# Pooling matmuls that take two key rows at a time, half-tile weight folding, and single mask and output buffers

A Trainium2 kernel in raw Bass, reviewed for correctness before it was run.

## The reference

~~~python
import numpy as np
import jax
import jax.numpy as jnp
def _softmax(x, axis=-1):
    return jax.nn.softmax(x, axis=axis)
def _gelu(x):
    return jax.nn.gelu(x, approximate=True)
def _silu(x):
    return jax.nn.silu(x)
def _sigmoid(x):
    return jax.nn.sigmoid(x)
def _layernorm(x, axis=-1, eps=1e-05):
    m = jnp.mean(x, axis=axis, keepdims=True)
    v = jnp.var(x, axis=axis, keepdims=True)
    return (x - m) / jnp.sqrt(v + eps)
def _scatter_add(tgt, idx, src, axis=0):
    return tgt.at[idx].add(src)
def _segment_sum(src, seg, n):
    return jax.ops.segment_sum(src, seg, n)
kernel_name = 'mk_rec_standalone_d1_rec_r8_ef249e'
def setup_inputs(seed: int=0):
    np.random.seed(seed)
    _w = jnp.asarray
    def _rec_inputs():
        import jax
        import jax.numpy as jnp
        _rk = jax.random.key(seed)
        r_q = -9.80646e-05 + 1.00041 * jax.random.normal(jax.random.fold_in(_rk, 1), (2048, 128), jnp.float32)
        r_k = -9.97791e-05 + 0.999858 * jax.random.normal(jax.random.fold_in(_rk, 2), (2048, 200, 128), jnp.float32)
        r_mask = jax.random.randint(jax.random.fold_in(_rk, 3), (2048, 200), 0, 2, jnp.int32)
        return (r_q, r_k, r_mask)
    r_q, r_k, r_mask = _rec_inputs()
    def _L0_rec_setup():
        import jax, jax.numpy as jnp
        import numpy as np
        B, L, D, H = (512, 200, 128, 64)
        NEG = -1000000000.0
        key = jax.random.key(seed)
        ks = jax.random.split(key, 6)
        q = jax.random.normal(ks[0], (B, D), dtype=jnp.float32)
        k = jax.random.normal(ks[1], (B, L, D), dtype=jnp.float32)
        mask = jax.random.randint(ks[2], (B, L), 0, 2, dtype=jnp.int32)
        W1 = jax.random.normal(ks[3], (4 * D, H), dtype=jnp.float32) * (1.0 / np.sqrt(4 * D))
        b1 = jnp.zeros((H,), dtype=jnp.float32)
        alpha = jnp.full((1,), 0.25, dtype=jnp.float32)
        W2 = jax.random.normal(ks[4], (H, 1), dtype=jnp.float32) * (1.0 / np.sqrt(H))
        b2 = jnp.zeros((1,), dtype=jnp.float32)
        return {'q': q, 'k': k, 'mask': mask, 'W1': W1, 'b1': b1, 'alpha': alpha, 'W2': W2, 'b2': b2}
    _L0_rec_all = _L0_rec_setup()
    _L0_rec_in = {k: v for k, v in _L0_rec_all.items() if k in ('W1', 'b1', 'alpha', 'W2', 'b2')}
    del _L0_rec_all
    return {'r_q': r_q, 'r_k': r_k, 'r_mask': r_mask, 'L0_rec_W1': _L0_rec_in['W1'], 'L0_rec_b1': _L0_rec_in['b1'], 'L0_rec_alpha': _L0_rec_in['alpha'], 'L0_rec_W2': _L0_rec_in['W2'], 'L0_rec_b2': _L0_rec_in['b2']}
def reference(r_q, r_k, r_mask, L0_rec_W1, L0_rec_b1, L0_rec_alpha, L0_rec_W2, L0_rec_b2):
    import jax
    import jax.numpy as jnp
    def _L0_rec_ref(q, k, mask, W1, b1, alpha, W2, b2):
        import jax, jax.numpy as jnp
        import numpy as np
        B, L, D, H = (512, 200, 128, 64)
        NEG = -1000000000.0
        qe = jnp.broadcast_to(q[:, None, :], k.shape)
        feat = jnp.concatenate([qe, k, qe - k, qe * k], axis=-1)
        h = feat @ W1 + b1
        h = jnp.where(h >= 0, h, alpha[0] * h)
        a = (h @ W2 + b2)[..., 0]
        a = jnp.where(mask == 0, jnp.float32(NEG), a)
        w = jax.nn.softmax(a, axis=-1)
        return jnp.einsum('bl,bld->bd', w, k)
    y = _L0_rec_ref(r_q, r_k, r_mask, L0_rec_W1, L0_rec_b1, L0_rec_alpha, L0_rec_W2, L0_rec_b2)
    return y
_drawn_inputs = setup_inputs
def setup_inputs(seed=0):
    import zlib
    import numpy as np
    out = dict(_drawn_inputs(seed))
    spreads = {'L0_rec_b1': (0.0, 0.275)}
    factors = {}
    for name, (base, spread) in spreads.items():
        noise = np.random.default_rng([zlib.crc32(name.encode()), seed]).standard_normal(out[name].shape)
        drawn = base * np.exp(spread * noise) if base else spread * noise
        out[name] = jnp.asarray(drawn.astype(out[name].dtype))
    for name, factor in factors.items():
        out[name] = (out[name] * factor).astype(out[name].dtype)
    return out
~~~

## The kernel before

This version passed the check below.

~~~python
import math
from contextlib import ExitStack
import concourse.bass as bass
from concourse import mybir
F32 = mybir.dt.float32
I32 = mybir.dt.int32
ALU = mybir.AluOpType
ACT = mybir.ActivationFunctionType
AX_X = mybir.AxisListType.X
P = 128
B, L, D, H = 2048, 200, 128, 64
SUB = 16
KP = P // SUB
J = L // KP
TILES = B // SUB
GT = 4
GROUPS = TILES // GT
SLOTS = 10
LAG = 6
AHEAD = SLOTS - LAG - 1
STEPS = TILES + LAG + 2
QUADS = 4
QP = P // QUADS
HALF_Q = QP // 2
BQ = SUB // QUADS
CD = D // QP
HALVES = 2
PAIRS = 4
TBUF = 3
ABUF = 3
CUTS = [0, 12, J]
PIECES = len(CUTS) - 1
LOAD_CUT = [0, 9, 18, J]
LOADS = len(LOAD_CUT) - 1
LANES = 4
HEAD_J = 12
HSETS = 3
BLOCK = 256
BLOCK_AT = 65
STEP_LEN = 392
NEG = -1000000000.0
def ge(eng, sem, value):
    if value > 0:
        eng.wait_ge(sem, value)
def attention_pooling(nc, r_q, r_k, r_mask, W1, b1, alpha, W2, b2, out):
    k_tiles = r_k.rearrange("(n b) (i j) d -> n (b i) (j d)", b=SUB, i=KP)
    mask_rows = r_mask.rearrange("(g s c w) l -> g c s w l", s=GT, c=QUADS, w=BQ)
    out_rows = out.rearrange("(g s c w) d -> g c s w d", s=GT, c=QUADS, w=BQ)
    q_rows = r_q.rearrange("(t y a w) d -> a y t (w d)", y=QP, a=QUADS, w=BQ)
    w1_rows = W1.rearrange("(f x) h -> x f h", x=QP)
    probs_dram = nc.dram_tensor("probs_scratch", [2, P, L], F32, kind="Internal").ap()
    probs_tiles = probs_dram.rearrange("x (c h s w) (i j) -> x h s c (w i) j", c=QUADS, h=2, s=GT, i=KP)[:, 0]
    with ExitStack() as ctx:
        def sb(name, shape, dt=F32):
            return ctx.enter_context(nc.sbuf_tensor(name, shape, dt))
        def ps(name, shape):
            return ctx.enter_context(nc.psum_tensor(name, shape, F32))
        def sem(name):
            return ctx.enter_context(nc.semaphore(name))
        keys = sb("keys", [P, SLOTS, J * D])
        keysT = sb("keysT", [P, TBUF, J * P])
        weff = sb("weff", [P, 2, BQ, CD, H])
        act = sb("act", [P, ABUF, QUADS, L])
        masks = sb("masks", [P, 2, L], I32)
        logits = sb("logits", [P, L])
        expd = sb("expd", [P, 2, L])
        probs_k = sb("probs_k", [P, 2, GT, J])
        pool_w = sb("pool_w", [P, 2, J, SUB])
        parts = sb("parts", [P, GT, D])
        pooled = sb("pooled", [P, 2, D])
        neg_max = sb("neg_max", [P, 1])
        exp_sum = sb("exp_sum", [P, 2])
        inv_sum = sb("inv_sum", [P, 2])
        own_b = sb("own_b", [P, SUB])
        quad_b = sb("quad_b", [P, SUB])
        place = sb("place", [P, GT, P])
        neg = sb("neg", [P, 1])
        nshift = sb("nshift", [P, GROUPS])
        qX = sb("qX", [P, TILES, BQ, CD])
        wk = sb("wk", [P, CD, H])
        al = sb("al", [P, 1])
        al1 = sb("al1", [P, 1])
        sgn2 = sb("sgn2", [P, 1])
        sgn = sb("sgn", [P, 1])
        wp = sb("wp", [P, CD, H])
        b1s = sb("b1s", [P, 1])
        b1c = sb("b1c", [P, 1])
        b2c = sb("b2c", [P, 1])
        w2c = sb("w2c", [P, 1])
        w2win = sb("w2win", [P, 2 * HALF_Q - 2])
        biast = sb("biast", [P, TILES, HALVES, QUADS])
        hP = ps("hP", [P, 6, 512])
        scoreP = ps("scoreP", [P, 512])
        poolP = ps("poolP", [P, 512])
        keys_in = [[sem(f"keys_in{y}_{x}") for x in range(LOADS)] for y in range(LANES)]
        block_begun = sem("block_begun")
        head_done = sem("head_done")
        mask_in = [sem(f"mask_in{x}") for x in range(2)]
        q_in = sem("q_in")
        w1_in = sem("w1_in")
        params_in = sem("params_in")
        consts_base = sem("consts_base")
        consts_done = sem("consts_done")
        zeroed = sem("zeroed")
        fold = sem("fold")
        qx_done = sem("qx_done")
        bias_mm = sem("bias_mm")
        bias_done = sem("bias_done")
        shift_mm = sem("shift_mm")
        keysT_done = sem("keysT_done")
        weffq_done = sem("weffq_done")
        weff_done = sem("weff_done")
        main_done = sem("main_done")
        t_done = sem("t_done")
        act_done = sem("act_done")
        score_done = sem("score_done")
        logits_ready = sem("logits_ready")
        scores_read = sem("scores_read")
        max_done = sem("max_done")
        exp_done = sem("exp_done")
        inv_done = sem("inv_done")
        probs_out = sem("probs_out")
        probs_in = [sem(f"probs_in{x}") for x in range(2 * GT)]
        poolw_done = sem("poolw_done")
        part_done = sem("part_done")
        parts_done = sem("parts_done")
        pooled_done = sem("pooled_done")
        pooled_moved = sem("pooled_moved")
        out_done = [sem(f"out_done{x}") for x in range(2)]
        w1 = act[:].rearrange("p k a l -> p (k a l)")[:, 0:4 * CD * H].rearrange("p (f c h) -> p f c h", f=4, c=CD)
        bias = keysT[:, 2, 0:TILES * HALVES * QUADS].rearrange("p (n k a) -> p n k a", k=HALVES, a=QUADS)
        wq = pool_w[:, 0, :, :].rearrange("p j b -> p (j b)")[:, 0:CD * H].rearrange("p (c h) -> p c h", c=CD)
        q_sb = keys[:, SLOTS - 1, 0:B // P * D]
        begun = []
        block = ctx.enter_context(nc.Block())
        @block.tensor
        def _(pe):
            t_ = nc.tensor
            waits, sent, blocks, step = 0, BLOCK_AT, 0, (0, 0)
            def wait(sem, value):
                nonlocal waits
                if value > 0:
                    pe.wait_ge(sem, value)
                    waits += 1
            def matmul(*args, **flags):
                nonlocal waits, sent
                sent += waits // 2 + 4
                waits = 0
                return t_.matmul(*args, **flags)
            def in_new_block():
                nonlocal blocks
                new = sent // BLOCK > blocks
                blocks = sent // BLOCK
                if new and GT <= step[0] < TILES:
                    begun.append(step[0] + (sent - step[1]) / STEP_LEN)
                    return True
                return False
            def pair_block(p, c):
                n, k, pair = p // PAIRS, p // 2 % 2, p % 2
                kT = keysT[:, n % TBUF, :].rearrange("p (j c y) -> p j c y", j=J, c=CD)
                for a in (2 * pair, 2 * pair + 1):
                    for r in range(2):
                        w = 2 * k + r
                        mm = matmul(hP[H * r:H * r + H, 2 * (p % HSETS) + a % 2, 0:L],
                                       weff[QP * a:QP * a + QP, n % 2, w, c, :],
                                       kT[QP * a:QP * a + QP, :, c, KP * w:KP * w + KP],
                                       start=(c == 0), stop=(c == CD - 1))
                        if r == 0 and a % 2 == 0 and in_new_block():
                            mm.then_inc(block_begun, 1)
                return mm
            def first_layer(p):
                begins = p < PAIRS * TILES
                if begins:
                    if p % PAIRS == 0:
                        wait(keysT_done, PIECES * (p // PAIRS + 1))
                        wait(weff_done, p // PAIRS + 1)
                    wait(act_done, p - HSETS + 1)
                for c in range(CD // 2):
                    if p > 0:
                        mm = pair_block(p - 1, c + CD // 2)
                        if c == CD // 2 - 1:
                            mm.then_inc(main_done, 1)
                    if begins:
                        pair_block(p, c)
            def second_layer(n, k):
                wait(act_done, PAIRS * n + 2 * k + 2)
                if n == 0 and k == 0:
                    wait(fold, 11)
                if n % GT == 0 and k == 0:
                    wait(scores_read, n // GT)
                t = HALVES * (n % GT) + k
                for a in range(QUADS):
                    mm = matmul(scoreP[QP * a:QP * a + HALF_Q, 0:L],
                                   w2win[:, HALF_Q - 2 - 2 * t:2 * HALF_Q - 2 - 2 * t],
                                   act[:, (HALVES * n + k) % ABUF, a, :], start=(t == 0), stop=(t == HALVES * GT - 1))
                    if a == 0 and in_new_block():
                        mm.then_inc(block_begun, 1)
                mm.then_inc(score_done, 1)
            def pool_keys(m, j0, j1):
                if j0 == 0:
                    wait(poolw_done, m + 1)
                    wait(parts_done, m)
                    wait(pooled_moved, m // GT)
                for j in range(j0, j1):
                    c = j % QUADS
                    mm = matmul(poolP[QP * c:QP * c + SUB, 0:D], pool_w[:, m % 2, j, :],
                                   keys[:, m % SLOTS, j * D:(j + 1) * D], start=(j < QUADS), stop=(j + QUADS >= J))
                    if c == 1 and in_new_block():
                        mm.then_inc(block_begun, 1)
                mm.then_inc(part_done if j1 == J else head_done, 1)
            def add_parts(g):
                wait(consts_done, GT)
                wait(parts_done, GT * (g + 1))
                for t in range(GT):
                    mm = matmul(poolP[:, D:2 * D], place[:, t, :], parts[:, t, :], start=(t == 0),
                                   stop=(t == GT - 1))
                mm.then_inc(pooled_done, 1)
            wait(fold, 7)
            wait(qx_done, 1)
            q_cols = qX[:].rearrange("p n (k r) c -> p r c n k", r=2)
            for c in range(CD):
                for a in range(QUADS):
                    for r in range(2):
                        mm = matmul(hP[H * r:H * r + H, a, 0:TILES * HALVES], wq[QP * a:QP * a + QP, c, :],
                                       q_cols[QP * a:QP * a + QP, r, c], start=(c == 0), stop=(c == CD - 1))
            mm.then_inc(bias_mm, 1)
            wait(fold, 10)
            wait(bias_done, QUADS)
            by_group = bias[:].rearrange("p (g s) k a -> p s k a g", s=GT)
            for s in range(GT):
                for k in range(HALVES):
                    t = HALVES * s + k
                    for a in range(QUADS):
                        mm = matmul(scoreP[QP * a:QP * a + HALF_Q, 0:GROUPS],
                                       w2win[:, HALF_Q - 2 - 2 * t:2 * HALF_Q - 2 - 2 * t], by_group[:, s, k, a, :],
                                       start=(t == 0), stop=(t == HALVES * GT - 1))
            mm.then_inc(shift_mm, 1)
            for n in range(STEPS):
                step = (n, sent)
                m = n - LAG
                late = n > LAG and m % GT == 0
                if n <= TILES:
                    first_layer(PAIRS * n)
                if n < TILES:
                    first_layer(PAIRS * n + 1)
                if 0 <= n - 1 < TILES:
                    second_layer(n - 1, 0)
                if late and m <= TILES:
                    add_parts(m // GT - 1)
                if 0 <= m < TILES and not late:
                    pool_keys(m, 0, HEAD_J)
                if n < TILES:
                    first_layer(PAIRS * n + 2)
                    first_layer(PAIRS * n + 3)
                if 0 <= n - 1 < TILES:
                    second_layer(n - 1, 1)
                if 0 <= m < TILES:
                    pool_keys(m, 0 if late else HEAD_J, J)
        @block.sync
        def _(sp):
            def load_part(n, x):
                at = slice(LOAD_CUT[x] * D, LOAD_CUT[x + 1] * D)
                sp.dma_start(keys[:, n % SLOTS, at], k_tiles[n][:, at]).then_inc(keys_in[n % LANES][x], 16)
            def load_keys(n):
                for x in range(LOADS):
                    load_part(n, x)
            def load_mask(g):
                for c in range(QUADS):
                    sp.dma_start(masks[QP * c:QP * c + HALF_Q, g % 2, :],
                                 mask_rows[g, c]).then_inc(mask_in[g % 2], 16)
            sp.dma_start(al[:], alpha.rearrange("(a b) -> a b", b=1).broadcast_to([P, 1])).then_inc(params_in, 16)
            sp.dma_start(b2c[:], b2.rearrange("(a b) -> a b", b=1).broadcast_to([P, 1])).then_inc(params_in, 16)
            for r in range(2):
                sp.dma_start(b1c[H * r:H * r + H, :], b1.rearrange("(a b) -> a b", b=1)).then_inc(params_in, 16)
                sp.dma_start(w2c[H * r:H * r + H, :], W2).then_inc(params_in, 16)
            for a in range(QUADS):
                sp.dma_start(q_sb[QP * a:QP * a + QP, :].rearrange("y (t e) -> y t e", e=BQ * D),
                             q_rows[a]).then_inc(q_in, 16)
            for a in range(QUADS):
                sp.dma_start(w1[QP * a:QP * a + QP].rearrange("x f c h -> x (f c) h"),
                             w1_rows).then_inc(w1_in, 16)
            load_keys(0)
            for n in range(1, SLOTS):
                if n > 2:
                    for x in range(LOADS):
                        sp.wait_ge(keys_in[(n - 2) % LANES][x], ((n - 2) // LANES + 1) * 16)
                if n == 3:
                    sp.wait_ge(zeroed, 1)
                    load_mask(0)
                    load_mask(1)
                if n == SLOTS - 1:
                    sp.wait_ge(qx_done, 1)
                load_keys(n)
            def first_at(place):
                return sum(at < place for at in begun)
            def write_probs(g):
                sp.wait_ge(exp_done, g + 1)
                ge(sp, poolw_done, (g - 1) * GT)
                sp.dma_start(probs_dram[g % 2], expd[:, g % 2, :]).then_inc(probs_out, 16)
            def read_probs(g):
                sp.wait_ge(probs_out, (g + 1) * 16)
                for t in range(GT):
                    sp.dma_start(probs_k[:, g % 2, t, :], probs_tiles[g % 2, t]
                                 ).then_inc(probs_in[GT * (g % 2) + t], 16)
            def write_out(g):
                sp.wait_ge(pooled_moved, g + 1)
                for c in range(QUADS):
                    sp.dma_start(out_rows[g, c], pooled[QP * c:QP * c + HALF_Q, g % 2, :]
                                 ).then_inc(out_done[g % 2], 16)
            write_at = [first_at(GT * (g + 1) + 1.05) - 1 for g in range(GROUPS)]
            mask_at = [first_at(GT * (g + 1) + 2.0) for g in range(GROUPS)]
            out_at = [first_at(GT * (g + 1) + LAG + 0.7) for g in range(GROUPS)]
            last = len(begun)
            part = SLOTS * LOADS
            for b, at in enumerate(begun):
                sp.wait_ge(block_begun, b + 1)
                for y in range(LOADS):
                    n, x = part // LOADS, part % LOADS
                    m = n - SLOTS
                    many = (math.floor(at) + AHEAD + 1) * LOADS - part > LOADS
                    early = x == 0 and m % GT > 0
                    free_at = m + LAG + 0.5 if early else m + LAG + 0.96
                    if n >= TILES or at < free_at or (y == LOADS - 1 and not many):
                        break
                    if early:
                        sp.wait_ge(head_done, m + 1 - m // GT)
                    else:
                        sp.wait_ge(part_done, m + 1)
                    load_part(n, x)
                    part += 1
                for g in range(GROUPS):
                    if write_at[g] + 1 == b:
                        read_probs(g)
                    if mask_at[g] == b and g + 2 < GROUPS:
                        sp.wait_ge(scores_read, g + 1)
                        load_mask(g + 2)
                    if out_at[g] == b:
                        write_out(g)
                    if write_at[g] == b and GT * (g + 1) < TILES:
                        write_probs(g)
            assert part == TILES * LOADS
            for g in range(GROUPS - 1):
                if out_at[g] == last and GT * (g + 1) + LAG < TILES:
                    write_out(g)
            write_probs(GROUPS - 1)
            read_probs(GROUPS - 1)
            for g in range(GROUPS):
                if out_at[g] == last and GT * (g + 1) + LAG >= TILES:
                    write_out(g)
            for x in range(2):
                sp.wait_ge(out_done[x], 16 * QUADS * (GROUPS // 2))
        @block.gpsimd
        def _(pool):
            g_ = nc.gpsimd
            def weights(n):
                ge(pool, weff_done, n)
                ge(pool, main_done, PAIRS * (n - 1))
                g_.tensor_tensor(weff[:, n % 2, :, :, :], qX[:, n, :, :].unsqueeze(3).broadcast_to([P, BQ, CD, H]),
                                 wp[:].unsqueeze(1).broadcast_to([P, BQ, CD, H]), ALU.mult
                                 ).then_inc(weffq_done, 1)
                pool.wait_ge(weffq_done, n + 1)
                g_.tensor_tensor(weff[:, n % 2, :, :, :], weff[:, n % 2, :, :, :],
                                 wk[:].unsqueeze(1).broadcast_to([P, BQ, CD, H]), ALU.add
                                 ).then_inc(weff_done, 1)
            g_.memset(own_b[:], 1.0).then_inc(consts_base, 1)
            g_.memset(quad_b[:], 0.0).then_inc(consts_base, 1)
            g_.memset(place[:], 0.0).then_inc(consts_base, 1)
            pool.wait_ge(fold, 7)
            pool.wait_ge(qx_done, 1)
            weights(0)
            pool.wait_ge(consts_base, 3)
            g_.affine_select(out=own_b[:], in_=own_b[:], compare_op=ALU.is_ge, fill=0.0, base=0,
                             pattern=[[-KP, SUB]], channel_multiplier=1).then_inc(consts_base, 1)
            pool.wait_ge(consts_base, 4)
            g_.affine_select(out=own_b[:], in_=own_b[:], compare_op=ALU.is_ge, fill=0.0, base=KP - 1,
                             pattern=[[KP, SUB]], channel_multiplier=-1).then_inc(consts_base, 1)
            for c in range(QUADS):
                pool.wait_ge(consts_base, 5 + c)
                g_.affine_select(out=quad_b[:], in_=quad_b[:], compare_op=ALU.not_equal, fill=1.0,
                                 base=-QP * c, pattern=[[-1, SUB]], channel_multiplier=1
                                 ).then_inc(consts_base, 1)
            pool.wait_ge(consts_base, 5 + QUADS)
            for t in range(GT):
                g_.tensor_copy(place[:, t, :].rearrange("p (c z) -> p c z", c=QUADS)[:, :, BQ * t:BQ * t + BQ],
                               quad_b[:].rearrange("p (c w) -> p c w", c=QUADS)).then_inc(consts_done, 1)
            for n in range(STEPS):
                if n + 1 < TILES:
                    weights(n + 1)
                m = n + 1 - LAG
                if 0 <= m < TILES:
                    g, t = m // GT, m % GT
                    pool.wait_ge(probs_in[GT * (g % 2) + t], (g // 2 + 1) * 16)
                    ge(pool, part_done, m - 1)
                    g_.tensor_tensor(pool_w[:, m % 2, :, :],
                                     probs_k[:, g % 2, t, :].unsqueeze(2).broadcast_to([P, J, SUB]),
                                     own_b[:].unsqueeze(1).broadcast_to([P, J, SUB]), ALU.mult
                                     ).then_inc(poolw_done, 1)
        @block.scalar
        def _(act_e):
            a_ = nc.scalar
            def scale_pair(p):
                if not 0 <= p < PAIRS * TILES:
                    return
                n, k, pair, h = p // PAIRS, p // 2 % 2, p % 2, p // 2
                act_e.wait_ge(main_done, p + 1)
                if pair == 0:
                    ge(act_e, score_done, h - ABUF + 1)
                for a in (2 * pair, 2 * pair + 1):
                    a_.activation(act[:, h % ABUF, a, :], hP[:, 2 * (p % HSETS) + a % 2, 0:L], ACT.Identity,
                                  bias=biast[:, n, k, a:a + 1], scale=slope).then_inc(t_done, 1)
            def fill(g):
                a_.activation(logits[:], neg[:].broadcast_to([P, L]), ACT.Identity, bias=nshift[:, g:g + 1]).then_inc(logits_ready, 1)
            act_e.wait_ge(params_in, 6 * 16)
            slope = act_e.alloc_register("slope")
            a_.reg_load(slope, al[0:1, 0:1].bitcast(I32))
            a_.preload_act_table(ACT.Exp)
            act_e.wait_ge(bias_done, QUADS + 1)
            for n in range(STEPS):
                m = n - 1 - LAG
                if 0 <= m < TILES:
                    act_e.wait_ge(part_done, m + 1)
                    ge(act_e, pooled_done, m // GT)
                    a_.activation(parts[:, m % GT, :], poolP[:, 0:D], ACT.Copy).then_inc(parts_done, 1)
                scale_pair(PAIRS * n - 1)
                scale_pair(PAIRS * n)
                if n == 0:
                    act_e.wait_ge(fold, 11)
                    fill(0)
                if m % GT == GT - 1 and 0 <= m < TILES:
                    g = m // GT
                    act_e.wait_ge(pooled_done, g + 1)
                    act_e.wait_ge(inv_done, g + 1)
                    ge(act_e, out_done[g % 2], g // 2 * 16 * QUADS)
                    a_.activation(pooled[:, g % 2, :], poolP[:, D:2 * D], ACT.Copy,
                                  scale=inv_sum[:, g % 2:g % 2 + 1]).then_inc(pooled_moved, 1)
                scale_pair(PAIRS * n + 1)
                scale_pair(PAIRS * n + 2)
                g = n // GT - 1
                if n % GT == 0 and 0 <= g < GROUPS:
                    act_e.wait_ge(max_done, g + 1)
                    ge(act_e, probs_out, (g - 1) * 16)
                    ge(act_e, inv_done, g - 1)
                    a_.activation(expd[:, g % 2, :], logits[:], ACT.Exp, bias=neg_max[:],
                                  accum_out=exp_sum[:, g % 2:g % 2 + 1]).then_inc(exp_done, 1)
                    if g + 1 < GROUPS:
                        act_e.wait_ge(exp_done, g + 1)
                        fill(g + 1)
        @block.vector
        def _(dve):
            v_ = nc.vector
            def transpose_piece(n, piece):
                if n >= TILES:
                    return
                for x in range(LOADS):
                    if CUTS[piece] <= LOAD_CUT[x] < CUTS[piece + 1]:
                        dve.wait_ge(keys_in[n % LANES][x], (n // LANES + 1) * 16)
                if piece == 0:
                    ge(dve, main_done, PAIRS * (n + 1 - TBUF))
                j0, j1 = CUTS[piece:piece + 2]
                v_.transpose(keysT[:, n % TBUF, j0 * D:j1 * D], keys[:, n % SLOTS, j0 * D:j1 * D]).then_inc(keysT_done, 1)
            def activate(p):
                if not 0 <= p < PAIRS * TILES:
                    return
                h, pair = p // 2 % ABUF, p % 2
                dve.wait_ge(t_done, 2 * p + 2)
                bank = 2 * (p % HSETS)
                v_.tensor_tensor(act[:, h, 2 * pair:2 * pair + 2, :], hP[:, bank:bank + 2, 0:L],
                                 act[:, h, 2 * pair:2 * pair + 2, :], ALU.max).then_inc(act_done, 1)
            def mask_scores(g):
                dve.wait_ge(score_done, HALVES * GT * (g + 1))
                dve.wait_ge(logits_ready, g + 1)
                dve.wait_ge(mask_in[g % 2], (g // 2 + 1) * (16 * QUADS))
                v_.copy_predicated(logits[:].rearrange("p (i j) -> p i j", i=KP),
                                   masks[:, g % 2, :].rearrange("p (i j) -> p i j", i=KP),
                                   scoreP[:, 0:L].rearrange("p (j i) -> p i j", i=KP)
                                   ).then_inc(scores_read, 1)
                dve.wait_ge(scores_read, g + 1)
                ge(dve, exp_done, g)
                v_.tensor_reduce(neg_max[:], logits[:], AX_X, ALU.max, negate=True).then_inc(max_done, 1)
            v_.memset(masks[:].rearrange("p a l -> p (a l)"), 0).then_inc(zeroed, 1)
            v_.memset(scoreP[:], 0.0)
            v_.memset(poolP[:], 0.0)
            v_.memset(w2win[:], 0.0).then_inc(zeroed, 1)
            v_.memset(neg[:], NEG).then_inc(zeroed, 1)
            dve.wait_ge(q_in, 16 * QUADS)
            v_.transpose(qX[:].rearrange("p (t y) w c -> p t (w c) y", y=QP), q_sb).then_inc(qx_done, 1)
            dve.wait_ge(w1_in, 16 * QUADS)
            dve.wait_ge(params_in, 6 * 16)
            v_.tensor_scalar(sgn2[:], al[:], 1.0, 2.0, ALU.is_le, ALU.mult).then_inc(fold, 1)
            v_.tensor_tensor(wq[:], w1[:, 0, :, :], w1[:, 2, :, :], ALU.add).then_inc(fold, 1)
            v_.tensor_tensor(wk[:], w1[:, 1, :, :], w1[:, 2, :, :], ALU.subtract).then_inc(fold, 1)
            dve.wait_ge(fold, 1)
            v_.tensor_scalar(sgn[:], sgn2[:], 1.0, None, ALU.subtract).then_inc(fold, 1)
            dve.wait_ge(fold, 4)
            v_.tensor_scalar(wk[:], wk[:], sgn[:], None, ALU.mult).then_inc(fold, 1)
            v_.tensor_scalar(wp[:], w1[:, 3, :, :], sgn[:], None, ALU.mult).then_inc(fold, 1)
            v_.tensor_scalar(wq[:], wq[:], sgn[:], None, ALU.mult).then_inc(fold, 1)
            v_.tensor_scalar(b1s[:], b1c[:], sgn[:], None, ALU.mult).then_inc(fold, 1)
            v_.tensor_scalar(al1[:], al[:], 1.0, None, ALU.subtract).then_inc(fold, 1)
            dve.wait_ge(zeroed, 2)
            for r in range(2):
                mm = v_.tensor_scalar(w2win[H * r:H * r + H, HALF_Q - 2 + r:HALF_Q - 1 + r], w2c[H * r:H * r + H, :],
                                      sgn[H * r:H * r + H, :], None, ALU.mult)
            mm.then_inc(fold, 1)
            transpose_piece(0, 0)
            dve.wait_ge(bias_mm, 1)
            dve.wait_ge(fold, 9)
            for a in range(QUADS):
                v_.tensor_scalar(bias[:, :, :, a], hP[:, a, 0:TILES * HALVES].rearrange("p (n k) -> p n k", k=HALVES),
                                 b1s[:], None, ALU.add).then_inc(bias_done, 1)
            dve.wait_ge(bias_done, QUADS)
            v_.tensor_scalar(biast[:], bias[:], al1[:], None, ALU.mult).then_inc(bias_done, 1)
            transpose_piece(0, 1)
            dve.wait_ge(shift_mm, 1)
            v_.tensor_scalar(nshift[:], scoreP[:, 0:GROUPS], b2c[:], -1.0, ALU.add, ALU.mult).then_inc(fold, 1)
            transpose_piece(1, 0)
            for n in range(STEPS):
                g = n // GT - 1
                activate(PAIRS * n - 1)
                activate(PAIRS * n)
                if n % GT == 1 and 0 <= g < GROUPS:
                    dve.wait_ge(exp_done, g + 1)
                    ge(dve, pooled_moved, g - 1)
                    v_.reciprocal(inv_sum[:, g % 2:g % 2 + 1], exp_sum[:, g % 2:g % 2 + 1]).then_inc(inv_done, 1)
                transpose_piece(n + 1, 1)
                activate(PAIRS * n + 1)
                if n % GT == 0 and 0 <= g < GROUPS:
                    mask_scores(g)
                activate(PAIRS * n + 2)
                transpose_piece(n + 2, 0)
_INS = ["r_q", "r_k", "r_mask", "L0_rec_W1", "L0_rec_b1", "L0_rec_alpha", "L0_rec_W2", "L0_rec_b2"]
def kernel(**inputs):
    import numpy as np
    import concourse.bacc as bacc
    from concourse.bass_utils import run_bass_kernel_spmd
    nc = bacc.Bacc("TRN2", target_bir_lowering=False, num_devices=1)
    arrays, args = {}, []
    for name in _INS:
        a = np.ascontiguousarray(inputs[name])
        arrays[f"in_{name}"] = a
        args.append(nc.dram_tensor(f"in_{name}", a.shape, mybir.dt.from_np(a.dtype), kind="ExternalInput").ap())
    args.append(nc.dram_tensor("out_rows", (B, D), F32, kind="ExternalOutput").ap())
    attention_pooling(nc, *args)
    r = run_bass_kernel_spmd(nc, [arrays], core_ids=[0])
    return r.results[0]["out_rows"]
~~~

## The change

The change shortens the TensorE step by pooling two key rows per matmul: a 32-column stationary operand meets 256 moving columns, and only the diagonal 16×128 blocks of the result are kept. `add_parts` picks those blocks with a sliding one-hot window `place[:, h, x:x+P]`, so 25 pooling matmuls per tile become 13. The effective weights are now folded and handed over per half tile, so TensorE can start sooner. `masks` and `pooled` become single buffers to pay for the wider `parts`, and the load-pacing constants follow the shorter step.

~~~diff
--- before.py
+++ after.py
@@ -32,13 +32,14 @@
 PIECES = len(CUTS) - 1
 LOAD_CUT = [0, 9, 18, J]
 LOADS = len(LOAD_CUT) - 1
 LANES = 4
-HEAD_J = 12
+ROWS = 2
+HEAD_J = 16
 HSETS = 3
 BLOCK = 256
 BLOCK_AT = 65
-STEP_LEN = 392
+STEP_LEN = 344
 NEG = -1000000000.0
 def ge(eng, sem, value):
     if value > 0:
         eng.wait_ge(sem, value)
@@ -60,21 +61,21 @@
         keys = sb("keys", [P, SLOTS, J * D])
         keysT = sb("keysT", [P, TBUF, J * P])
         weff = sb("weff", [P, 2, BQ, CD, H])
         act = sb("act", [P, ABUF, QUADS, L])
-        masks = sb("masks", [P, 2, L], I32)
+        masks = sb("masks", [P, L], I32)
         logits = sb("logits", [P, L])
         expd = sb("expd", [P, 2, L])
         probs_k = sb("probs_k", [P, 2, GT, J])
         pool_w = sb("pool_w", [P, 2, J, SUB])
-        parts = sb("parts", [P, GT, D])
-        pooled = sb("pooled", [P, 2, D])
+        parts = sb("parts", [P, GT, ROWS * D])
+        pooled = sb("pooled", [P, D])
         neg_max = sb("neg_max", [P, 1])
         exp_sum = sb("exp_sum", [P, 2])
         inv_sum = sb("inv_sum", [P, 2])
         own_b = sb("own_b", [P, SUB])
-        quad_b = sb("quad_b", [P, SUB])
-        place = sb("place", [P, GT, P])
+        quad_b = sb("quad_b", [P, ROWS, SUB])
+        place = sb("place", [P, ROWS, BQ * (GT - 1) + P])
         neg = sb("neg", [P, 1])
         nshift = sb("nshift", [P, GROUPS])
         qX = sb("qX", [P, TILES, BQ, CD])
         wk = sb("wk", [P, CD, H])
@@ -172,9 +173,10 @@
                 begins = p < PAIRS * TILES
                 if begins:
                     if p % PAIRS == 0:
                         wait(keysT_done, PIECES * (p // PAIRS + 1))
-                        wait(weff_done, p // PAIRS + 1)
+                    if p % 2 == 0:
+                        wait(weff_done, p // 2 + 1)
                     wait(act_done, p - HSETS + 1)
                 for c in range(CD // 2):
                     if p > 0:
                         mm = pair_block(p - 1, c + CD // 2)
@@ -200,21 +202,26 @@
                 if j0 == 0:
                     wait(poolw_done, m + 1)
                     wait(parts_done, m)
                     wait(pooled_moved, m // GT)
-                for j in range(j0, j1):
-                    c = j % QUADS
-                    mm = matmul(poolP[QP * c:QP * c + SUB, 0:D], pool_w[:, m % 2, j, :],
-                                   keys[:, m % SLOTS, j * D:(j + 1) * D], start=(j < QUADS), stop=(j + QUADS >= J))
+                for j in range(j0, j1, ROWS):
+                    c, end = j // ROWS % QUADS, min(j + ROWS, J)
+                    mm = matmul(poolP[QP * c:QP * c + SUB * (end - j), 0:D * (end - j)],
+                                   pool_w[:, m % 2, j:end, :].rearrange("p j b -> p (j b)"),
+                                   keys[:, m % SLOTS, j * D:end * D],
+                                   start=(j < ROWS * QUADS), stop=(j + ROWS * QUADS >= J))
                     if c == 1 and in_new_block():
                         mm.then_inc(block_begun, 1)
                 mm.then_inc(part_done if j1 == J else head_done, 1)
             def add_parts(g):
-                wait(consts_done, GT)
+                wait(consts_done, ROWS)
                 wait(parts_done, GT * (g + 1))
                 for t in range(GT):
-                    mm = matmul(poolP[:, D:2 * D], place[:, t, :], parts[:, t, :], start=(t == 0),
-                                   stop=(t == GT - 1))
+                    x = BQ * (GT - 1 - t)
+                    for h in range(ROWS):
+                        mm = matmul(poolP[:, ROWS * D:(ROWS + 1) * D], place[:, h, x:x + P],
+                                       parts[:, t, h * D:(h + 1) * D], start=(t == 0 and h == 0),
+                                       stop=(t == GT - 1 and h == ROWS - 1))
                 mm.then_inc(pooled_done, 1)
             wait(fold, 7)
             wait(qx_done, 1)
             q_cols = qX[:].rearrange("p n (k r) c -> p r c n k", r=2)
@@ -265,9 +272,9 @@
                 for x in range(LOADS):
                     load_part(n, x)
             def load_mask(g):
                 for c in range(QUADS):
-                    sp.dma_start(masks[QP * c:QP * c + HALF_Q, g % 2, :],
+                    sp.dma_start(masks[QP * c:QP * c + HALF_Q, :],
                                  mask_rows[g, c]).then_inc(mask_in[g % 2], 16)
             sp.dma_start(al[:], alpha.rearrange("(a b) -> a b", b=1).broadcast_to([P, 1])).then_inc(params_in, 16)
             sp.dma_start(b2c[:], b2.rearrange("(a b) -> a b", b=1).broadcast_to([P, 1])).then_inc(params_in, 16)
             for r in range(2):
@@ -286,9 +293,8 @@
                         sp.wait_ge(keys_in[(n - 2) % LANES][x], ((n - 2) // LANES + 1) * 16)
                 if n == 3:
                     sp.wait_ge(zeroed, 1)
                     load_mask(0)
-                    load_mask(1)
                 if n == SLOTS - 1:
                     sp.wait_ge(qx_done, 1)
                 load_keys(n)
             def first_at(place):
@@ -304,9 +310,9 @@
                                  ).then_inc(probs_in[GT * (g % 2) + t], 16)
             def write_out(g):
                 sp.wait_ge(pooled_moved, g + 1)
                 for c in range(QUADS):
-                    sp.dma_start(out_rows[g, c], pooled[QP * c:QP * c + HALF_Q, g % 2, :]
+                    sp.dma_start(out_rows[g, c], pooled[QP * c:QP * c + HALF_Q, :]
                                  ).then_inc(out_done[g % 2], 16)
             write_at = [first_at(GT * (g + 1) + 1.05) - 1 for g in range(GROUPS)]
             mask_at = [first_at(GT * (g + 1) + 2.0) for g in range(GROUPS)]
             out_at = [first_at(GT * (g + 1) + LAG + 0.7) for g in range(GROUPS)]
@@ -318,9 +324,9 @@
                     n, x = part // LOADS, part % LOADS
                     m = n - SLOTS
                     many = (math.floor(at) + AHEAD + 1) * LOADS - part > LOADS
                     early = x == 0 and m % GT > 0
-                    free_at = m + LAG + 0.5 if early else m + LAG + 0.96
+                    free_at = m + LAG + 0.52 if early else m + LAG + 0.96
                     if n >= TILES or at < free_at or (y == LOADS - 1 and not many):
                         break
                     if early:
                         sp.wait_ge(head_done, m + 1 - m // GT)
@@ -330,11 +336,11 @@
                     part += 1
                 for g in range(GROUPS):
                     if write_at[g] + 1 == b:
                         read_probs(g)
-                    if mask_at[g] == b and g + 2 < GROUPS:
+                    if mask_at[g] == b and g + 1 < GROUPS:
                         sp.wait_ge(scores_read, g + 1)
-                        load_mask(g + 2)
+                        load_mask(g + 1)
                     if out_at[g] == b:
                         write_out(g)
                     if write_at[g] == b and GT * (g + 1) < TILES:
                         write_probs(g)
@@ -351,42 +357,47 @@
                 sp.wait_ge(out_done[x], 16 * QUADS * (GROUPS // 2))
         @block.gpsimd
         def _(pool):
             g_ = nc.gpsimd
-            def weights(n):
-                ge(pool, weff_done, n)
-                ge(pool, main_done, PAIRS * (n - 1))
-                g_.tensor_tensor(weff[:, n % 2, :, :, :], qX[:, n, :, :].unsqueeze(3).broadcast_to([P, BQ, CD, H]),
-                                 wp[:].unsqueeze(1).broadcast_to([P, BQ, CD, H]), ALU.mult
+            def weights(n, k):
+                h, two = HALVES * n + k, slice(2 * k, 2 * k + 2)
+                ge(pool, weff_done, h)
+                ge(pool, main_done, PAIRS * (n - 2) + 2 * k + 2)
+                g_.tensor_tensor(weff[:, n % 2, two, :, :],
+                                 qX[:, n, two, :].unsqueeze(3).broadcast_to([P, 2, CD, H]),
+                                 wp[:].unsqueeze(1).broadcast_to([P, 2, CD, H]), ALU.mult
                                  ).then_inc(weffq_done, 1)
-                pool.wait_ge(weffq_done, n + 1)
-                g_.tensor_tensor(weff[:, n % 2, :, :, :], weff[:, n % 2, :, :, :],
-                                 wk[:].unsqueeze(1).broadcast_to([P, BQ, CD, H]), ALU.add
+                pool.wait_ge(weffq_done, h + 1)
+                g_.tensor_tensor(weff[:, n % 2, two, :, :], weff[:, n % 2, two, :, :],
+                                 wk[:].unsqueeze(1).broadcast_to([P, 2, CD, H]), ALU.add
                                  ).then_inc(weff_done, 1)
             g_.memset(own_b[:], 1.0).then_inc(consts_base, 1)
             g_.memset(quad_b[:], 0.0).then_inc(consts_base, 1)
             g_.memset(place[:], 0.0).then_inc(consts_base, 1)
             pool.wait_ge(fold, 7)
             pool.wait_ge(qx_done, 1)
-            weights(0)
+            for k in range(HALVES):
+                weights(0, k)
             pool.wait_ge(consts_base, 3)
             g_.affine_select(out=own_b[:], in_=own_b[:], compare_op=ALU.is_ge, fill=0.0, base=0,
                              pattern=[[-KP, SUB]], channel_multiplier=1).then_inc(consts_base, 1)
             pool.wait_ge(consts_base, 4)
             g_.affine_select(out=own_b[:], in_=own_b[:], compare_op=ALU.is_ge, fill=0.0, base=KP - 1,
                              pattern=[[KP, SUB]], channel_multiplier=-1).then_inc(consts_base, 1)
-            for c in range(QUADS):
-                pool.wait_ge(consts_base, 5 + c)
-                g_.affine_select(out=quad_b[:], in_=quad_b[:], compare_op=ALU.not_equal, fill=1.0,
-                                 base=-QP * c, pattern=[[-1, SUB]], channel_multiplier=1
-                                 ).then_inc(consts_base, 1)
-            pool.wait_ge(consts_base, 5 + QUADS)
-            for t in range(GT):
-                g_.tensor_copy(place[:, t, :].rearrange("p (c z) -> p c z", c=QUADS)[:, :, BQ * t:BQ * t + BQ],
-                               quad_b[:].rearrange("p (c w) -> p c w", c=QUADS)).then_inc(consts_done, 1)
+            for h in range(ROWS):
+                for c in range(QUADS):
+                    pool.wait_ge(consts_base, 5 + QUADS * h + c)
+                    g_.affine_select(out=quad_b[:, h, :], in_=quad_b[:, h, :], compare_op=ALU.not_equal, fill=1.0,
+                                     base=-QP * c - SUB * h, pattern=[[-1, SUB]], channel_multiplier=1
+                                     ).then_inc(consts_base, 1)
+            pool.wait_ge(consts_base, 5 + QUADS * ROWS)
+            for h in range(ROWS):
+                g_.tensor_copy(place[:, h, BQ * (GT - 1):].rearrange("p (c z) -> p c z", c=QUADS)[:, :, 0:BQ],
+                               quad_b[:, h, :].rearrange("p (c w) -> p c w", c=QUADS)).then_inc(consts_done, 1)
             for n in range(STEPS):
-                if n + 1 < TILES:
-                    weights(n + 1)
+                for k in range(HALVES):
+                    if n + 1 < TILES:
+                        weights(n + 1, k)
                 m = n + 1 - LAG
                 if 0 <= m < TILES:
                     g, t = m // GT, m % GT
                     pool.wait_ge(probs_in[GT * (g % 2) + t], (g // 2 + 1) * 16)
@@ -419,9 +430,9 @@
                 m = n - 1 - LAG
                 if 0 <= m < TILES:
                     act_e.wait_ge(part_done, m + 1)
                     ge(act_e, pooled_done, m // GT)
-                    a_.activation(parts[:, m % GT, :], poolP[:, 0:D], ACT.Copy).then_inc(parts_done, 1)
+                    a_.activation(parts[:, m % GT, :], poolP[:, 0:ROWS * D], ACT.Copy).then_inc(parts_done, 1)
                 scale_pair(PAIRS * n - 1)
                 scale_pair(PAIRS * n)
                 if n == 0:
                     act_e.wait_ge(fold, 11)
@@ -429,10 +440,10 @@
                 if m % GT == GT - 1 and 0 <= m < TILES:
                     g = m // GT
                     act_e.wait_ge(pooled_done, g + 1)
                     act_e.wait_ge(inv_done, g + 1)
-                    ge(act_e, out_done[g % 2], g // 2 * 16 * QUADS)
-                    a_.activation(pooled[:, g % 2, :], poolP[:, D:2 * D], ACT.Copy,
+                    ge(act_e, out_done[(g + 1) % 2], (g + 1) // 2 * 16 * QUADS)
+                    a_.activation(pooled[:], poolP[:, ROWS * D:(ROWS + 1) * D], ACT.Copy,
                                   scale=inv_sum[:, g % 2:g % 2 + 1]).then_inc(pooled_moved, 1)
                 scale_pair(PAIRS * n + 1)
                 scale_pair(PAIRS * n + 2)
                 g = n // GT - 1
@@ -470,15 +481,15 @@
                 dve.wait_ge(score_done, HALVES * GT * (g + 1))
                 dve.wait_ge(logits_ready, g + 1)
                 dve.wait_ge(mask_in[g % 2], (g // 2 + 1) * (16 * QUADS))
                 v_.copy_predicated(logits[:].rearrange("p (i j) -> p i j", i=KP),
-                                   masks[:, g % 2, :].rearrange("p (i j) -> p i j", i=KP),
+                                   masks[:].rearrange("p (i j) -> p i j", i=KP),
                                    scoreP[:, 0:L].rearrange("p (j i) -> p i j", i=KP)
                                    ).then_inc(scores_read, 1)
                 dve.wait_ge(scores_read, g + 1)
                 ge(dve, exp_done, g)
                 v_.tensor_reduce(neg_max[:], logits[:], AX_X, ALU.max, negate=True).then_inc(max_done, 1)
-            v_.memset(masks[:].rearrange("p a l -> p (a l)"), 0).then_inc(zeroed, 1)
+            v_.memset(masks[:], 0).then_inc(zeroed, 1)
             v_.memset(scoreP[:], 0.0)
             v_.memset(poolP[:], 0.0)
             v_.memset(w2win[:], 0.0).then_inc(zeroed, 1)
             v_.memset(neg[:], NEG).then_inc(zeroed, 1)
~~~

## The check

The check is the build for the chip, then a run in the instruction-level simulator with its race detector on. The run must end, and the outputs must be finite and agree with the reference within bounds. The ways it can end:

A. it passes
B. a data race: two accesses to the same memory (SBUF, PSUM or DRAM) that nothing orders, a PSUM bank conflict among them
C. a semaphore race: a wait that different increments can meet, or an increment or clear that is not ordered with a wait and can change what the wait sees
D. deadlock or hang: instructions wait on each other for ever, whether the build finds the cycle, the simulator stops, or the run times out
E. NaN or inf turns up in an output or on the way
F. wrong values: finite, but they differ from the reference by more than the check allows
G. a read of memory that was never written or still holds another tile's data, or an access out of bounds
H. the build refuses the kernel: no space, an operand or instruction that the hardware rules do not allow, or a check of the builder such as low-precision accumulation
I. the chip stops the program with an error

## The review, before the run

**Pooling layout.** `j` runs 0, 2, …, 24, and `c = j // ROWS % QUADS`.
- The first four matmuls (j = 0, 2, 4, 6) have `start` and write all 32 rows × 256 columns of their quadrant. PSUM bits are cleared per bank and quadrant (the Trainium skill, "PSUM — Partial Sum Buffer"), so the four interleaved groups do not disturb each other.
- Stops fall on j = 18, 20, 22, 24, one per quadrant.
- `HEAD_J = 16` is even, so no pair is split. The early reload of keys rows 0–8 waits for `head_done`, which covers rows 0–15.
- Off-diagonal blocks are finite and are never selected.

**Selection.** `quad_b[p,h,b]` is 1 where p = 32c + 16h + b. `place` holds it at 12 + 32c + w. The window at x = 4(3−t) moves it to 4t + 32c + w, the old output row. Block h reads columns `h*D:(h+1)*D`, so the sum is right. The widest window ends at 140, the allocated width.

**Constants.** `consts_base` goes 3, 4, 5, then eight selects to 13. The last wait is 5 + 8 = 13. `consts_done` reaches 2, and `add_parts` waits for `ROWS`.

**weff halves.** Half k of tile n−2 is last read by pair 4(n−2)+2k+1. That pair's completion makes `main_done` 4(n−2)+2k+2, exactly the Pool wait. TensorE waits `weff_done` p//2+1 = 2n+k+1 at each even pair. Writes to one half and reads of the other touch different bytes.

**masks.** `load_mask(g + 1)` follows `scores_read` ≥ g+1, so the predicated copy has finished. The last load is g = 30 at place 126.0. Steps 126 and 127 send 376 + 343 instructions, more than two blocks, so its block exists. The mask is needed at step 128.

**pooled.** ACT for group g waits `out_done[(g + 1) % 2]` ≥ (g+1)//2·64, which is the completion of `write_out(g-1)`. That is issued near place 4g+6.7, and ACT needs it at step 4g+10. At the tail, `write_out(29)` comes before `write_probs(31)`. Then `read_probs(31)`, `write_out(30)` and `write_out(31)` follow in order, so no cycle forms.

**poolP.** It uses columns 0:256 and 256:384 of one bank. `add_parts` waits `parts_done`, and the next `pool_keys` waits `parts_done` and `pooled_moved`. TensorE and ACT therefore never overlap there. `parts` slots are guarded by `pooled_done`.

**SP pacing.**
- A step sends 343, 344, 376, 343 instructions over four steps, so blocks are about 0.74 step apart.
- Following `part` by hand near the end gives 375 after 122.03, 381 after 124.18, 383 after 124.92 and 384 after 125.67. The assertion holds.
- The `many` rule keeps tile s+2 loaded around the start of step s.
- `write_at[0]` is index 0 (place about 4.35). `read_probs(g)` comes no later than about 4(g+1)+1.8, before TensorE needs it in step 4(g+1)+2.
- While SP waits for `exp_done`, nothing on that path needs a load not yet issued.

**Space.** `parts` grows by 2048 bytes and `quad_b` by 64. `masks`, `pooled` and `place` give back 800 + 512 + 928. The total falls by 128 bytes to about 212,000, under 208 KiB.

**Uninitialised reads.** `parts` copies all 128 rows × 256 columns. Each tile's four starting matmuls write every one of them.

**Least trust.** Quadrant 0 opens its group on 32 × 256 but closes it with j = 24 on 16 × 128, so rows 16–31 and columns 128–255 never see `stop`. The skill page says the last-matmul flag has no effect on hardware and partial sums may be read when synchronised. The arithmetic is right, because bits are set and the final write only adds. A stricter per-element group check in the tool would object here. Otherwise the risk is a pacing wait.

Chances: A 0.74, B 0.04, C 0.01, D 0.05, E 0.01, F 0.03, G 0.05, H 0.05, I 0.02.

Forecast: A

## The result

The version passed the check. It also gave the right result on a Trainium2 chip.

## Which parts matter

Each of these was run through the same check:

- the change without its part at lines 204 to 290 (from `for j in range(j0, j1):`) of the kernel before: was refused by the build ("AssertionError: matmul output partition dimension mismatch: expected 140 (lhsT free dimension), but got 128 /   line 137, in attention_pooling: @block.tensor /   line 251, in _: add_parts(m // GT - 1)")
- the change without its part at lines 355 to 388 (from `def weights(n):`) of the kernel before: was refused by the build ("ValueError: Input dims and shape must have the same length. input_dims = [["p"], ["c", "w"]], input_shape = [128, 2, 16] /   line 549, in kernel: attention_pooling(nc, *args) /   line 358, in attention_pooling: @block.gpsimd")
- the change without its part at lines 423 to 480 (from `a_.activation(parts[:, m % GT, :], poolP[:, 0:D], ACT.Copy).then_inc(p`) of the kernel before: was refused by the build ("AssertionError: activation free size mismatch: AP[0] has 256 elements per partition, AP[1] has 128 elements per partition /   line 554, in kernel: attention_pooling(nc, *args) /   line 409, in attention_pooling: @block.scalar")

## Why

The check passed and the chip gave the right result. The reasons below come from the code. The three partial runs settle only how shapes hang together.

**Two rows per matmul.** `for j in range(j0, j1, ROWS):` makes 13 matmuls per tile. With `c, end = j // ROWS % QUADS, min(j + ROWS, J)`, the matmuls at j = 0, 2, 4, 6 carry `start`, one per quadrant, and each writes 32 rows × 256 columns. The Trainium skill ("PSUM — Partial Sum Buffer") has `start` clear the bits of one bank only in the quadrants written, so these groups may stay open together. Had `start=(j < QUADS)` been kept, j = 4 and j = 6 would have opened their groups without `start`, and on the chip they would have added to what the previous tile left in quadrants 2 and 3, except on a tile that follows `add_parts`, whose own `start` clears the bits of the whole bank (not run).

The last matmul, j = 24, closes quadrant 0 on only 16 rows × 128 columns. The check accepted the later read of all 256 columns.

**Picking the diagonal blocks.** `base=-QP * c - SUB * h` puts a one at partition 32c + 16h + b. `place` stores it at column 12 + 32(b // 4) + b % 4, whichever quadrant c it came from, and the window starts at `x = BQ * (GT - 1 - t)`. The result lands in row 4t + 32(b // 4) + b % 4, which `out_rows` expects. A window at `BQ * t` would reverse the four tiles of a group and give finite wrong values (not run).

**Half-tile weights.** Half k of a `weff` buffer is last read by pair 4(n−2)+2k+1, whose end brings `main_done` to 4(n−2)+2k+2. `ge(pool, main_done, PAIRS * (n - 2) + 2 * k + 2)` waits for exactly that. In the other direction, `wait(weff_done, p // 2 + 1)` asks for 2n+k+1, the number of halves finished. Keeping `p // PAIRS + 1` would let TensorE read halves not yet written (not run).

**Single mask buffer.** `load_mask(g + 1)` follows `sp.wait_ge(scores_read, g + 1)`, which the predicated copy signals. Leaving `load_mask(1)` in the prologue would overwrite group 0's mask with nothing to order it (not run).

**Single output buffer.** ACT waits `ge(act_e, out_done[(g + 1) % 2], (g + 1) // 2 * 16 * QUADS)`. For g = 31 that is 16 × 64 on `out_done[0]`, reached once groups 0, 2, …, 30 have been written. At the tail, SP issues `write_out(30)` before `write_out(31)`, so ACT's wait can be met. The old `out_done[g % 2]` wait would have guarded group g−2 and left the write of g−1 unguarded (not run).

**The pooling bank.** `add_parts` waits `parts_done` of the whole group. The next `pool_keys` waits `parts_done` and `pooled_moved`. TensorE writes and ACT reads of `poolP` therefore never meet.

**Partial runs.** Without the TensorE part, which also held the SP mask-load lines, the old `place[:, t, :]` met the 140-wide tensor: "expected 140 (lhsT free dimension), but got 128". Without the GpSimd part, the old rearrange met a three-dimensional `quad_b`. Without the ACT part, which also held the VectorE mask lines, 256 elements per partition met 128. All three stopped in the build, so the ordering in them was never exercised.

**Not settled.** No run isolates a single wait, the mask or output buffer, or `HEAD_J`. The pacing constants place loads at build time and `assert part == TILES * LOADS` held. How much slack they leave is not shown, and neither is any gain in speed.

## On a chip

A simulator pass alone leaves open engine timings that differ. The waits named above keep TensorE and ACT apart on the `poolP` bank, where the Trainium skill's PSUM page says an overlap ends in an error status on hardware. The stated result closes the question of values for the run made, since the version was also right on a Trainium2 chip. Nothing shown covers repeated runs, other inputs or speed.

## The review in hindsight

The forecast was right. What decided it was counting each changed wait against its increments: the `weff` half against `main_done` 4(n−2)+2k+2, `consts_base` up to 13, and `out_done` of the other parity for the single `pooled` buffer. The selection arithmetic from 12 + 32c + w to 4t + 32c + w, with c = b // 4 and w = b % 4 there, showed where each output row lands.

The place named as least trusted, quadrant 0 closing on "16 × 128", was harmless: the check accepted it. The review's reason, that the last-matmul flag has no effect on hardware and the final write only adds, holds for the chip; it does not say why the check accepted the read.

One part is thinner than the rest. The pacing paragraph states "375 after 122.03, 381 after 124.18" without the block list behind it, so a reader must rebuild that list from the code to repeat the count. The conclusion fits the run, which got past `assert part == TILES * LOADS`. That assertion checks only that every load is issued, though. Freedom from a cycle of waits rests on the review's argument about SP's order and on the run having ended.

## What to carry to other kernels

When a matmul is widened so that only diagonal blocks of its output count, check that each quadrant's first matmul carries `start` and covers everything read later, and carry one element through the selection to its output row. When a double buffer becomes single, the guard must move from the use two groups back to the use just before, and any prologue load of the second buffer must go or wait for the reader of the first. When work is handed over in halves, recount both directions: what the writer waits for and what the reader waits for. A build refusal over shapes after leaving a part out shows that shapes depend on each other and says nothing about ordering.
